# A change to a kernel

A Trainium2 kernel in Tile for eight cores. Each change is traced through the code before it is run; then its result is given, and at the end why.

## The inputs

From the reference program:

~~~python
kernel_name = 'mk_sandwich_d1_jaxref_r4_7a4c79'
_drawn_inputs = setup_float32
def setup_float32(seed: int=0):
    np.random.seed(seed)
    _w = jnp.asarray
    def _L0_attn_setup():
        import jax, jax.numpy as jnp
        import numpy as np
        B, N, D = (8, 256, 256)
        H = 16
        HD = D // H
        key = jax.random.key(0)
        ks = jax.random.split(key, 5)
        s = 0.02
        return {'x': jax.random.normal(ks[0], (B, N, D), dtype=jnp.float32), 'w_attn': jax.random.normal(ks[1], (D, 3 * D), dtype=jnp.float32) * s, 'b_attn': jnp.zeros((3 * D,), dtype=jnp.float32), 'w_proj': jax.random.normal(ks[2], (D, D), dtype=jnp.float32) * s, 'b_proj': jnp.zeros((D,), dtype=jnp.float32)}
    _L0_attn_in = _L0_attn_setup()
    def _L0_ffn_setup():
        import jax, jax.numpy as jnp
        import numpy as np
        D_IN, D_HID = (256, 1024)
        def _ternary(key, shape):
            return jax.random.randint(key, shape, -1, 2).astype(jnp.float32)
        def _tlin(x, w, s):
            return jnp.einsum('bsi,oi->bso', x, w) * s
        key = jax.random.key(0)
        ks = jax.random.split(key, 12)
        inv = lambda fan: 1.0 / np.sqrt(fan).astype(np.float32)
        return {'x': jax.random.normal(ks[0], (4, 512, D_IN), dtype=jnp.float32), 'w1_w': _ternary(ks[1], (D_HID, D_IN)), 'w1_s': jax.random.uniform(ks[2], (D_HID,), dtype=jnp.float32) * inv(D_IN), 'w2_w': _ternary(ks[3], (D_HID, D_IN)), 'w2_s': jax.random.uniform(ks[4], (D_HID,), dtype=jnp.float32) * inv(D_IN), 'h1_w': _ternary(ks[5], (D_HID, D_HID)), 'h1_s': jax.random.uniform(ks[6], (D_HID,), dtype=jnp.float32) * inv(D_HID), 'h2_w': _ternary(ks[7], (D_HID, D_HID)), 'h2_s': jax.random.uniform(ks[8], (D_HID,), dtype=jnp.float32) * inv(D_HID), 'w3_w': _ternary(ks[9], (D_IN, D_HID)), 'w3_s': jax.random.uniform(ks[10], (D_IN,), dtype=jnp.float32) * inv(D_HID)}
    _L0_ffn_in = _L0_ffn_setup()
    _d = {'L0_attn_x': _L0_attn_in['x'], 'L0_attn_w_attn': _L0_attn_in['w_attn'], 'L0_attn_b_attn': _L0_attn_in['b_attn'], 'L0_attn_w_proj': _L0_attn_in['w_proj'], 'L0_attn_b_proj': _L0_attn_in['b_proj'], 'L0_ffn_w1_w': _L0_ffn_in['w1_w'], 'L0_ffn_w1_s': _L0_ffn_in['w1_s'], 'L0_ffn_w2_w': _L0_ffn_in['w2_w'], 'L0_ffn_w2_s': _L0_ffn_in['w2_s'], 'L0_ffn_h1_w': _L0_ffn_in['h1_w'], 'L0_ffn_h1_s': _L0_ffn_in['h1_s'], 'L0_ffn_h2_w': _L0_ffn_in['h2_w'], 'L0_ffn_h2_s': _L0_ffn_in['h2_s'], 'L0_ffn_w3_w': _L0_ffn_in['w3_w'], 'L0_ffn_w3_s': _L0_ffn_in['w3_s']}
    _x0 = _d['L0_attn_x']
    _d['L0_attn_x'] = jax.random.normal(jax.random.fold_in(jax.random.key(0), 1), (1, 4096, 256), dtype=_x0.dtype)
    del _x0
    return _d
def setup_float32(seed=0):
    import zlib
    import numpy as np
    out = dict(_drawn_inputs(seed))
    spreads = {'L0_attn_b_attn': (0.0, 0.1), 'L0_attn_b_proj': (0.0, 0.1)}
    factors = {}
    for name, (base, spread) in spreads.items():
        noise = np.random.default_rng([zlib.crc32(name.encode()), seed]).standard_normal(out[name].shape)
        drawn = base * np.exp(spread * noise) if base else spread * noise
        out[name] = jnp.asarray(drawn.astype(out[name].dtype))
    for name, factor in factors.items():
        out[name] = (out[name] * factor).astype(out[name].dtype)
    return out
def setup_inputs():
    return {k: jnp.asarray(v).astype(jnp.bfloat16) for k, v in setup_float32(0).items()}
~~~

## The kernel

This version passes the check below.

~~~python
import numpy as np
import ml_dtypes
from contextlib import ExitStack
import concourse.bass as bass
from concourse import mybir
BF = mybir.dt.bfloat16
F32 = mybir.dt.float32
ACT = mybir.ActivationFunctionType
ALU = mybir.AluOpType
ENG = mybir.EngineType
CORES = ("core_a", "core_b", "hbm")
GROUPS = [list(range(8))]
D = 256
EPS = 1e-5
CHUNKS = [(0, 256), (256, 384), (384, 512)]
BUDGET = 2048
SAFE_SCORE = 60.0
SAFE_ROW = (SAFE_SCORE * 4.0 / 257.0) ** 2 / 16.0
END = "end"
HOLD = "hold"
LOCK = "lock"
def input_shard_spec():
    return {
        "L0_ffn_w1_w": (CORES, None),
        "L0_ffn_w2_w": (CORES, None),
        "L0_ffn_h1_w": (CORES, None),
        "L0_ffn_h2_w": (CORES, None),
        "L0_ffn_w3_w": (None, CORES),
        "L0_ffn_w1_s": (CORES,),
        "L0_ffn_w2_s": (CORES,),
        "L0_ffn_h1_s": (CORES,),
        "L0_ffn_h2_s": (CORES,),
    }
def _masks():
    k = np.arange(128)[:, None]
    jj = np.arange(16)[None, :]
    return np.stack([(k <= 8 * jj + r) for r in range(8)]).astype(ml_dtypes.bfloat16)
def _slack():
    return (8 * np.arange(128)[:, None] + 7 - np.arange(1032)[None, :]).astype(np.float32)
PACKED = (0,)
def _stream():
    out, cur, fill = [], [], 0
    for ci, (c0, c1) in enumerate(CHUNKS):
        d0, d1 = c0 // 16, c1 // 16
        kbs = [0] + list(range(max(d0, 1), d1)) + list(range(1, d0))
        total = sum(c1 - max(c0, 16 * kb) for kb in kbs)
        cap = 512 if ci in PACKED else -(-total // (-(-total // 512) * 16)) * 16
        for Q in range(4):
            if cur and ci not in PACKED:
                out.append((cur, fill))
                cur, fill = [], 0
            for kb in kbs:
                lo = max(c0, 16 * kb)
                if kb == 0 and cur and fill + c1 - c0 > cap:
                    out.append((cur, fill))
                    cur, fill = [], 0
                while lo < c1:
                    n = min(c1 - lo, cap - fill)
                    cur.append((ci, Q, kb, lo, n, fill, kb == 0 and lo == c0, kb == kbs[-1], kb == kbs[-1] and lo + n == c1))
                    fill += n
                    lo += n
                    if fill == cap:
                        out.append((cur, fill))
                        cur, fill = [], 0
    if cur:
        out.append((cur, fill))
    return out
def kernel(tc, ins, outs):
    nc = tc.nc
    x = ins["L0_attn_x"]
    out = outs[0]
    pid = nc.sync.partition_id()
    iddram = nc.inline_tensor(np.eye(128).astype(ml_dtypes.bfloat16), name="kident")
    mdram = nc.inline_tensor(_masks(), name="kmasks")
    bdram = nc.inline_tensor(np.kron(np.eye(8), np.ones((16, 16))).astype(ml_dtypes.bfloat16), name="kblk")
    fdram = nc.inline_tensor(_slack(), name="kslack")
    with ExitStack() as es:
        P1 = es.enter_context(tc.tile_pool(name="persist", bufs=1))
        PW = es.enter_context(tc.tile_pool(name="work", bufs=3))
        PP = es.enter_context(tc.tile_pool(name="probs", bufs=6))
        OP = es.enter_context(tc.tile_pool(name="psO", bufs=1, space=bass.MemoryType.PSUM))
        MP = es.enter_context(tc.tile_pool(name="psM", bufs=1, space=bass.MemoryType.PSUM))
        eS = ExitStack()
        SP = eS.enter_context(tc.tile_pool(name="psS", bufs=3, space=bass.MemoryType.PSUM))
        e0 = ExitStack()
        P0 = e0.enter_context(tc.tile_pool(name="early", bufs=1))
        def st(nm="s"):
            return SP.tile([128, 2, 512], F32, tag="s", name=nm)
        def mt(nm):
            return MP.tile([128, 512], F32, tag="m", name=nm)[:]
        def ot():
            return OP.tile([128, 512], F32, tag="po", name="po")
        xkv = P0.tile([128, 4, D], BF, name="xkv")
        nc.sync.dma_start(out=xkv[:], in_=x[0].rearrange("(c t p) d -> c p t d", c=8, p=128)[bass.ds(pid, 1)].rearrange("o p t d -> (o p) t d"))
        xq = P1.tile([128, 4, D], BF, name="xq")
        nc.sync.dma_start(out=xq[:], in_=x[0].rearrange("(t p r) d -> r p t d", r=8, p=128)[bass.ds(pid, 1)].rearrange("o p t d -> (o p) t d"))
        dmask = P1.tile([128, 16], BF, name="dmask")
        nc.sync.dma_start(out=dmask[:], in_=mdram[bass.ds(pid, 1)].rearrange("o p f -> (o p) f"))
        wa = P0.tile([128, 2, 768], BF, name="wa")
        nc.scalar.dma_start(out=wa[:], in_=ins["L0_attn_w_attn"][:, :].rearrange("(c p) f -> p c f", p=128))
        ba = P0.tile([1, 768], BF, name="ba")
        nc.scalar.dma_start(out=ba[:], in_=ins["L0_attn_b_attn"][:].unsqueeze(0))
        ident = P1.tile([128, 128], BF, name="ident")
        nc.scalar.dma_start(out=ident[:], in_=iddram[:, :])
        blk = P0.tile([128, 128], BF, name="blk")
        nc.scalar.dma_start(out=blk[:], in_=bdram[:, :])
        wraw = P0.tile([128, 2816], BF, name="wraw")
        nc.sync.dma_start(out=wraw[:, 0:256], in_=ins["L0_ffn_w1_w"][:, :])
        nc.sync.dma_start(out=wraw[:, 256:512], in_=ins["L0_ffn_w2_w"][:, :])
        nc.sync.dma_start(out=wraw[:, 512:1536], in_=ins["L0_ffn_h1_w"][:, :])
        nc.sync.dma_start(out=wraw[:, 1536:2560], in_=ins["L0_ffn_h2_w"][:, :])
        nc.sync.dma_start(out=wraw[:, 2560:2816].rearrange("p (a i) -> p a i", a=2), in_=ins["L0_ffn_w3_w"][:, :].rearrange("(a p) i -> p a i", p=128))
        wp = P1.tile([128, 4, D], BF, name="wp")
        scol = P0.tile([128, 6], BF, name="scol")
        scf = P0.tile([128, 6], F32, name="scf")
        diag = P0.tile([128, 6, 128], BF, name="diag")
        vaug = [P1.tile([128, 32, 8, 32], BF, name=f"vaug{o}") for o in range(2)]
        qT = P1.tile([128, 4, 512], BF, name="qT")
        kown = P0.tile([128, 4, 512], BF, name="kown")
        vown = P0.tile([128, 2, 4, 128], BF, name="vown")
        wown = P0.tile([128, 2816], BF, name="wown")
        kall = P1.tile([128, 4, 8, 512], BF, name="kall")
        vall = [P0.tile([128, 8, 512], BF, name=f"vall{o}") for o in range(2)]
        wall = P1.tile([128, 8, 2816], BF, name="wall")
        two_ones = float(np.array([0x3F803F80], np.uint32).view(np.float32)[0])
        ALL = slice(0, 128)
        def ln_stats(src_list, parts=None):
            n = len(src_list)
            parts = parts or [ALL] * n
            r = parts[0] if n == 1 else ALL
            st6 = PW.tile([128, n, 6], F32, tag="st6", name="st6")
            mv = PW.tile([128, n, 2], F32, tag="mv", name="mv")
            if any(p != r for p in parts):
                nc.vector.memset(mv[:], 1.0)
            for i, s in enumerate(src_list):
                nc.vector.bn_stats(st6[parts[i], i, :], s)
            for i, s in enumerate(src_list):
                nc.vector.bn_aggr(mv[parts[i], i, :], st6[parts[i], i, :])
            ve = PW.tile([128, n], F32, tag="ve", name="ve")
            nc.vector.tensor_scalar(ve[r], mv[r, :, 1], EPS, None, ALU.add)
            rs = PW.tile([128, n], F32, tag="rs", name="rs")
            nc.gpsimd.tensor_tensor(rs[r], ve[r], mhalf[r, 0:n], op=ALU.pow)
            return mv, rs
        def normalize(dst, src, mv, rs, t, eng=None, r=ALL):
            (eng or nc.vector).tensor_scalar(dst, src, mv[r, t, 0:1], rs[r, t:t + 1], ALU.subtract, ALU.mult)
        mhalf = P1.tile([128, 8], F32, name="mhalf")
        mxq = P1.tile([128, 2], F32, name="mxq")
        ones = P1.tile([1, 128], BF, name="ones")
        warm = P1.tile([128, 128], BF, name="warm")
        wqk = P0.tile([128, 2, 2, 16, 32], BF, name="wqk")
        brow = P0.tile([1, 2, 16, 32], BF, name="brow")
        bcol = P0.tile([128, 2, 4], F32, name="bcol")
        onec = P0.tile([128, 1], BF, name="onec")
        bq4 = P0.tile([128, 4], F32, name="bq4")
        flag = P0.tile([1, 1], mybir.dt.int32, name="flag")
        xT = {}
        def spin(n, late=False):
            if n == 0:
                return
            pw = ot()[:] if late else mt("spin")
            for _ in range(n):
                nc.tensor.matmul(pw[:, 0:128], lhsT=warm[:], rhs=warm[:], start=True, stop=True)
        xnt = {}
        def norm(nm, src, mv, rs):
            xnt[nm] = []
            for t in range(4):
                xn = PW.tile([128, D], BF, tag="xn", name="xn", bufs=4)
                normalize(xn[:], src[:, t, :], mv, rs, t)
                xnt[nm].append(xn)
        def trans(nm, h, eng):
            if h == 0:
                xT[nm] = P0.tile([128, 2, 512], BF, name="xT_" + nm)
            ps = st()
            pt = ps[:].rearrange("p a b -> p (a b)").bitcast(BF)
            for i in range(2):
                for c in range(2):
                    nc.tensor.transpose(pt[:, 256 * i + 128 * c:256 * i + 128 * c + 128], xnt[nm][2 * h + i][:, 128 * c:128 * c + 128], ident[:])
            o_ = xT[nm][:, :, 256 * h:256 * h + 256].rearrange("p c (i f) -> p i c f", i=2)
            i_ = pt[:, 0:512].rearrange("p (i c f) -> p i c f", i=2, c=2)
            if eng == "s":
                nc.scalar.copy(o_, i_)
            else:
                nc.vector.tensor_copy(o_, i_)
        def qk(which, nm, Q, dst, eng):
            ps = st()
            for h in range(2):
                for c in range(2):
                    nc.tensor.matmul(ps[:, 0, 256 * h:256 * h + 256], lhsT=wqk[:, which, c, 4 * Q:4 * Q + 4, :].rearrange("p h d -> p (h d)"), rhs=xT[nm][:, c, 256 * h:256 * h + 256], start=(c == 0), stop=(c == 1))
            b = bcol[:, which, Q:Q + 1]
            if which == 0 and eng == "v":
                nc.vector.tensor_scalar(dst, ps[:, 0, :], b, 0.25, ALU.add, ALU.mult)
            elif which == 0:
                nc.scalar.activation(dst, ps[:, 0, :], ACT.Identity, bias=bq4[:, Q:Q + 1], scale=0.25)
            elif eng == "v":
                nc.vector.tensor_scalar(dst, ps[:, 0, :], b, None, ALU.add)
            else:
                nc.scalar.activation(dst, ps[:, 0, :], ACT.Identity, bias=b)
        def vproj(tt):
            ps = st()
            for i in range(2):
                t = 2 * tt + i
                for c in range(2):
                    nc.tensor.matmul(ps[:, i, 0:256], lhsT=xT["kv"][:, c, 128 * t:128 * t + 128], rhs=wa[:, c, 512:768], start=(c == 0), stop=(c == 1))
            (nc.vector.tensor_copy if tt else nc.scalar.copy)(vown[:, :, 2 * tt:2 * tt + 2, :].rearrange("p o t f -> p t o f"), ps[:, :, 0:256].rearrange("p t (o f) -> p t o f", o=2))
        with tc.manual_schedule(engines={ENG.PE, ENG.Activation, ENG.DVE, ENG.Pool}):
            nc.vector.memset(warm[:], 0.0)
            nc.vector.memset(ones[:], 1.0)
            nc.vector.memset(mhalf[:], -0.5)
            nc.vector.memset(onec[:], 1.0)
            nc.vector.memset(brow[:], 0.0)
            nc.vector.memset(brow[:, 1, :, 16:17], 1.0)
            nc.gpsimd.memset(wqk[:], 0.0)
            for o in range(2):
                nc.gpsimd.memset(vaug[o][:].rearrange("p k h d -> p (k h) d")[:, :, 16:32].bitcast(F32), two_ones)
            spin(38)
            nc.scalar.copy(brow[:, :, :, 0:16], ba[:, 0:512].rearrange("p (t h d) -> p t h d", t=2, d=16))
            for c in range(2):
                nc.scalar.copy(wqk[:, :, c, :, 0:16], wa[:, c, 0:512].rearrange("p (t h d) -> p t h d", t=2, d=16))
            pg = ot()[:].rearrange("p (a b) -> p a b", a=2)
            for which in range(2):
                for o in range(2):
                    f0 = 256 * which + 128 * o
                    dst = pg[:, which, 128 * o:128 * o + 128]
                    for c in range(2):
                        nc.tensor.matmul(dst, lhsT=wa[:, c, f0:f0 + 128], rhs=wa[:, c, f0:f0 + 128], start=(c == 0), stop=False)
                    nc.tensor.matmul(dst, lhsT=ba[:, f0:f0 + 128], rhs=ba[:, f0:f0 + 128], start=False, stop=True)
            pb = st()
            for which in range(2):
                for Q in range(4):
                    nc.tensor.matmul(pb[:, 0, 4 * which + Q:4 * which + Q + 1], lhsT=brow[:, which, 4 * Q:4 * Q + 4, :].rearrange("p h d -> p (h d)"), rhs=ones[:, 0:1], start=True, stop=True)
            nc.scalar.copy(bcol[:].rearrange("p w q -> p (w q)"), pb[:, 0, 0:8])
            nc.scalar.mul(bq4[:], pb[:, 0, 0:4], 0.25)
            spin(18)
            mvk, rsk = ln_stats([xkv[:, t, :] for t in range(4)])
            mvq, rsq = ln_stats([xq[:, t, :] for t in range(4)])
            norm("kv", xkv, mvk, rsk)
            trans("kv", 0, "s")
            spin(6)
            trans("kv", 1, "s")
            spin(9)
            norm("q", xq, mvq, rsq)
            qk(1, "kv", 0, kown[:, 0, :], "s")
            gq = P0.tile([128, 256], F32, name="gq")
            nc.vector.tensor_tensor(gq[:].rearrange("p (o f) -> p o f", o=2), pg[:, 0, 0:256].rearrange("p (o f) -> p o f", o=2), blk[:].unsqueeze(1).broadcast_to([128, 2, 128]), op=ALU.mult)
            gg = P0.tile([128, 256], F32, name="gg")
            nc.vector.tensor_tensor(gg[:], gq[:], pg[:, 1, 0:256], op=ALU.mult)
            gr = P0.tile([128, 2], F32, name="gr")
            nc.vector.tensor_reduce(gr[:], gg[:].rearrange("p (o f) -> p o f", o=2), axis=mybir.AxisListType.X, op=ALU.add)
            okf = P0.tile([128, 2], BF, name="okf")
            nc.vector.tensor_scalar(okf[:], gr[:], SAFE_ROW, None, ALU.is_le)
            trans("q", 0, "s")
            vproj(0)
            trans("q", 1, "v")
            vproj(1)
            pf = st()
            for o in range(2):
                nc.tensor.matmul(pf[0:1, 0, 0:1], lhsT=okf[:, o:o + 1], rhs=onec[:], start=(o == 0), stop=(o == 1))
            nc.vector.tensor_copy(flag[:], pf[0:1, 0, 0:1])
            qk(0, "q", 0, qT[:, 0, :], "v")
            qk(1, "kv", 1, kown[:, 1, :], "v")
            qk(0, "q", 1, qT[:, 1, :], "s")
            qk(1, "kv", 2, kown[:, 2, :], "v")
            qk(0, "q", 2, qT[:, 2, :], "s")
            last_t = CHUNKS[-1][0] // 128
            nc.vector.tensor_copy(mxq[:, 0:1], mvq[:, last_t, 0:1])
            nc.vector.tensor_scalar(mxq[:, 1:2], mvq[:, last_t, 1:2], EPS, None, ALU.add)
            nsafe = nc.values_load(flag[0:1, 0:1], min_val=0, max_val=256)
            qk(1, "kv", 3, kown[:, 3, :], "v")
            qk(0, "q", 3, qT[:, 3, :], "s")
        order = [("k", 0), ("v", 0), ("k", 1), ("k", 2), ("v", 1), ("k", 3)]
        with tc.collective(replica_groups=GROUPS, shared_outs=[kall[:]] + [t[:] for t in vall], sems=6) as cc:
            for i, (nm, a) in enumerate(order):
                dst = kall[:, a] if nm == "k" else vall[a][:]
                src = kown[:, a, :] if nm == "k" else vown[:, a, :, :].rearrange("p a f -> p (a f)")
                cc.remote_dma_broadcast_einops(dst, src, remote_sem=cc.sems[i], repeat="R p f -> S p R f")
            for i, (nm, a) in enumerate(order):
                cc.wait_inc(cc.sems[i], 16, acquire=[kall[:, a] if nm == "k" else vall[a][:]])
        with tc.If(nsafe < 256, preferred_fallthrough_block=False):
            slack = wqk[:].rearrange("p a c h d -> p (a c h d)").bitcast(F32)
            pen = wown[:, 0:2048].bitcast(F32)
            sm = xT["kv"][:].rearrange("p c f -> p (c f)").bitcast(F32)
            mneg = xT["q"][:, 0, 0:128]
            mx = PW.tile([128, 8], F32, tag="mx", name="mx", bufs=1)
            mm1 = PW.tile([128, 1], F32, tag="mm1", name="mm1", bufs=1)
            rowm = PW.tile([128, 4], F32, tag="rowm", name="rowm", bufs=1)
            nc.vector.memset(rowm[:], 0.0)
            for p in range(4):
                nc.vector.memset(rowm[32 * p:32 * p + 32, p:p + 1], 1.0)
            qz = [xT["q"][:, 1, 128 * p:128 * p + 128] for p in range(4)]
            tcol = PW.tile([128, 4], F32, tag="tcol", name="tcol", bufs=1)
            nc.sync.dma_start(out=slack, in_=fdram[:, bass.ds(7 - pid, 1024)])
            for t in range(4):
                nc.vector.memset(tcol[:, t:t + 1], 1024.0 * t)
            nc.vector.memset(mneg, 0.0)
            qv = qT[:].rearrange("p q (t f) -> p (q t) f", t=4)
            with tc.For_i(0, 4, 1) as Q:
                with tc.For_i(0, 4, 1) as t:
                    qd = qv[:, bass.ds(4 * Q + t, 1), :].rearrange("p o f -> p (o f)")
                    for p in range(4):
                        nc.vector.tensor_scalar(qz[p], qd, rowm[:, p:p + 1], None, ALU.mult)
                    for g in range(4):
                        nc.vector.tensor_scalar(pen, slack, tcol[:, bass.ds(t, 1)], -1024.0 * g, ALU.add, ALU.add)
                        nc.vector.tensor_scalar(pen, pen, 0.0, 1e30, ALU.min, ALU.mult)
                        for p in range(4):
                            ps = st()
                            for i in range(2):
                                nc.tensor.matmul(ps[:, i, :], lhsT=qz[p], rhs=kall[:, bass.ds(Q, 1), 2 * g + i, :].rearrange("p o f -> p (o f)"), start=True, stop=True)
                            for i in range(2):
                                nc.vector.tensor_tensor(sm, ps[:, i, :], pen[:, 512 * i:512 * i + 512], op=ALU.add)
                                nc.vector.tensor_reduce(mx[:, 4 + i:5 + i], sm, axis=mybir.AxisListType.X, op=ALU.max)
                            if g == 0:
                                nc.vector.tensor_tensor(mx[:, p:p + 1], mx[:, 4:5], mx[:, 5:6], op=ALU.max)
                            else:
                                nc.vector.tensor_tensor(mx[:, 6:7], mx[:, 4:5], mx[:, 5:6], op=ALU.max)
                                nc.vector.tensor_tensor(mx[:, p:p + 1], mx[:, p:p + 1], mx[:, 6:7], op=ALU.max)
                    for p in range(4):
                        nc.vector.tensor_scalar(mneg[:, 32 * p + 16:32 * p + 17], mx[:, p:p + 1], -1.0, None, ALU.mult)
                    ps = st()
                    pt = ps[:].rearrange("p a b -> p (a b)").bitcast(BF)
                    nc.tensor.transpose(pt[:, 0:128], mneg, ident[:])
                    nc.vector.tensor_tensor(qd, qd, pt[:, 0:128], op=ALU.add)
        nc.gpsimd.memset(wp[:], 0.0)
        for p in range(4):
            nc.sync.dma_start(out=wp[32 * p:32 * p + 16, :, :], in_=ins["L0_attn_w_proj"][:, :].rearrange("(q p d) f -> p d q f", p=4, d=16)[p])
        nc.sync.dma_start(out=wp[16:17, 0, :], in_=ins["L0_attn_b_proj"][:].unsqueeze(0))
        bv = P0.tile([128, 4], BF, name="bv")
        nc.gpsimd.memset(bv[:], 0.0)
        for p in range(4):
            nc.sync.dma_start(out=bv[32 * p:32 * p + 16, :], in_=ins["L0_attn_b_attn"][512:768].rearrange("(q p d) -> p d q", p=4, d=16)[p], allow_slow_non_contiguous=True)
        nc.sync.dma_start(out=bv[16:17, 0:1], in_=onec[0:1, 0:1])
        brow2 = brow[:, 0].rearrange("p h d -> p (h d)").rearrange("p (i f) -> p i f", i=2)
        for i, nm in enumerate(["w1_s", "w2_s", "h1_s", "h2_s"]):
            nc.sync.dma_start(out=scol[:, i:i + 1], in_=ins["L0_ffn_" + nm][:].unsqueeze(1), allow_slow_non_contiguous=True)
        nc.sync.dma_start(out=scol[:, 4:6], in_=ins["L0_ffn_w3_s"][:].rearrange("(a p) -> p a", p=128), allow_slow_non_contiguous=True)
        def vcopy(o, r0, r1):
            nc.vector.tensor_copy(vaug[o][:, 4 * r0:4 * r1, :, 0:16], vall[o][:, r0:r1, :].rearrange("p r (t h d) -> p (r t) h d", h=8, d=16))
        def setup():
            nc.vector.tensor_copy(scf[:], scol[:])
            nc.vector.tensor_scalar(scf[:, 1:2], scf[:, 1:2], 0.5, None, ALU.mult)
            for i in range(6):
                nc.vector.tensor_scalar(diag[:, i, :], ident[:], scf[:, i:i + 1], None, ALU.mult)
            kind = [0] * 2 + [1] * 2 + [2] * 8 + [3] * 8 + [4, 5]
            for g in range(0, 22, 4):
                n = min(4, 22 - g)
                pt = mt("wt")
                for i in range(g, g + n):
                    nc.tensor.matmul(pt[:, 128 * (i - g):128 * (i - g) + 128], lhsT=wraw[:, 128 * i:128 * i + 128], rhs=diag[:, kind[i], :], start=True, stop=True)
                nc.vector.tensor_copy(wown[:, 128 * g:128 * g + 128 * n], pt[:, 0:128 * n])
                yield END
            for r in range(0, 4, 2):
                vcopy(1, r, r + 2)
                yield END
            for o in range(2):
                for r in (4, 6):
                    vcopy(o, r, r + 2)
                    yield END
            for c in range(2):
                h = slice(128 * c, 128 * c + 128)
                ps = mt("bp")
                for Q in range(4):
                    nc.tensor.matmul(ps[0:1, 0:128], lhsT=bv[:, Q:Q + 1], rhs=wp[:, Q, h], start=(Q == 0), stop=(Q == 3))
                nc.vector.tensor_copy(brow2[:, 0, h], ps[0:1, 0:128])
                nc.vector.tensor_tensor(brow2[:, 1, h], ps[0:1, 0:128], brow2[:, 0, h], op=ALU.subtract)
                if c == 0:
                    yield END
            for i in range(2):
                nc.sync.dma_start(out=wp[16 + i:17 + i, 0, :], in_=brow2[:, i, :])
        shuf = [16 + (i % 16) for i in range(32)]
        rows = [[(t, slice(max(c0, 128 * t) - 128 * t, min(c1, 128 * t + 128) - 128 * t)) for t in range(c0 // 128, -(-c1 // 128))] for c0, c1 in CHUNKS]
        x1s = [P1.tile([128, len(a), D], F32, name=f"x1_{i}") for i, a in enumerate(rows)]
        aT = [P1.tile([128, 4, c1 - c0], BF, name=f"aT{i}") for i, (c0, c1) in enumerate(CHUNKS)]
        ofins = [P1.tile([128, len(a), D], BF, name=f"ofin{i}") for i, a in enumerate(rows)]
        class Tl:
            pass
        def make_tiles():
            ts = []
            for pieces, w in _stream():
                for pp in range(2):
                    t = Tl()
                    t.pieces, t.w, t.pp = pieces, w, pp
                    ts.append(t)
            return ts
        po_of = {}
        later = []
        def emit_S(t):
            t.s = st()
            for (_, Q, kb, lo, n, off, *_) in t.pieces:
                for i in range(2):
                    p = 2 * t.pp + i
                    nc.tensor.matmul(
                        t.s[:, i, off:off + n],
                        lhsT=kall[32 * p:32 * p + 32, Q, kb // 4, 128 * (kb % 4):128 * (kb % 4) + 128],
                        rhs=qT[32 * p:32 * p + 32, Q, lo:lo + n],
                        start=True, stop=True, tile_position=(32 * p, 0))
        def emit_E(t):
            t.pr = PP.tile([128, 2, 512], BF, tag="pr", name="pr")
            nc.scalar.activation(t.pr[:, :, 0:t.w], t.s[:, :, 0:t.w], ACT.Exp)
            for (_, _, kb, lo, n, off, *_) in t.pieces:
                a, b = max(lo, 16 * kb), min(lo + n, 16 * kb + 16)
                if a < b:
                    v = t.pr[:, :, off + a - lo:off + b - lo]
                    nc.vector.tensor_tensor(v, v, dmask[:, a - 16 * kb:b - 16 * kb].unsqueeze(1).broadcast_to([128, 2, b - a]), op=ALU.mult)
        def finish_heads(ci, Q):
            w = CHUNKS[ci][1] - CHUNKS[ci][0]
            end = ci == len(CHUNKS) - 1 and Q == 3
            po = po_of[ci, Q]
            oc = po
            if not end:
                oc = PW.tile([128, 256], F32, tag="oc", name="oc", bufs=2)
                nc.vector.tensor_copy(oc[:, 0:w], po[:, 0:w])
            rb = PW.tile([128, 256], F32, tag="rb", name="rb", bufs=2)
            nc.vector.stream_shuffle(rb[:, 0:w], oc[:, 0:w], shuf)
            def scale(a, b):
                nc.vector.reciprocal(rb[:, a:b], rb[:, a:b])
                nc.vector.tensor_tensor(aT[ci][:, Q, a:b], oc[:, a:b], rb[:, a:b], op=ALU.mult)
            if end:
                scale(0, w)
            else:
                later.extend(lambda a=a: scale(a, min(a + 128, w)) for a in range(0, w, 128))
        def emit_PV(ta, t, pieces):
            for k, (ci, Q, kb, lo, n, off, first, kend, done_) in enumerate(pieces):
                c0 = CHUNKS[ci][0]
                if first:
                    po_of[ci, Q] = ot()
                for p in range(4):
                    nc.tensor.matmul(
                        po_of[ci, Q][32 * p:32 * p + 32, lo - c0:lo - c0 + n],
                        lhsT=vaug[Q // 2][:, kb, 4 * (Q % 2) + p, :],
                        rhs=(ta, t)[p // 2].pr[:, p % 2, off:off + n],
                        start=first, stop=done_, tile_position=(0, 32 * p))
                if done_:
                    finish_heads(ci, Q)
                    if Q == 3 and ci < len(CHUNKS) - 1:
                        queue.append([ci, ffn(ci, False), 0])
                    return pieces[k + 1:]
            return []
        def ffn(ci, last):
            c0, c1 = CHUNKS[ci]
            w = c1 - c0
            nt = len(rows[ci])
            x1, ofin = x1s[ci], ofins[ci]
            pr = [r for _, r in rows[ci]]
            xqr = [xq[r, t, :] for t, r in rows[ci]]
            cl = [slice(128 * t + r.start - c0, 128 * t + r.stop - c0) for t, r in rows[ci]]
            def bank(nm):
                return tb(nm, last) if last or tail else mt(nm)
            def mm(dst, lhsT, rhs, k, n, pos=None):
                nc.tensor.matmul(dst, lhsT=lhsT, rhs=rhs, start=(k == 0), stop=(k == n - 1), **({"tile_position": (0, pos)} if pos is not None else {}))
            def rowmm(dst, t, lhsT, rhs, k, n):
                mm(dst[pr[t], 256 * t:256 * t + 256], lhsT, rhs, k, n, None if pr[t] == ALL else pr[t].start)
            def copy_rows(dst, src, eng):
                full = [t for t in range(nt) if pr[t] == ALL]
                if full:
                    eng(dst[:, 0:len(full), :], src[:, 0:256 * len(full)].rearrange("p (t f) -> p t f", t=len(full)))
                for t in range(nt):
                    if pr[t] != ALL:
                        eng(dst[pr[t], t, :], src[pr[t], 256 * t:256 * t + 256])
            ysb = None if last else PL.tile([128, nt, D], F32, tag=f"z{ci}", name="ysb", bufs=1)
            if not last:
                for _ in range(nt + 1):
                    yield -2
            if not last:
                yield LOCK
            py = bank("py")
            for t in range(nt):
                for Q in range(4):
                    if last and Q == 3:
                        yield -4
                    yield 256
                    rowmm(py, t, aT[ci][:, Q, cl[t]], wp[:, Q, :], Q, 4)
            if last:
                ysb = py[:, 0:256 * nt].rearrange("p (t f) -> p t f", t=nt)
            else:
                copy_rows(ysb, py, nc.vector.tensor_copy)
                yield END
            mv, rs = ln_stats([ysb[pr[t], t, :] for t in range(nt)], pr)
            yield -6 if last else -2
            eng = nc.vector if last else nc.gpsimd
            for t in range(nt):
                yn = PW.tile([128, D], F32, tag="ynl" if last else "yn", name="yn", bufs=1 if last else 2)
                r = pr[t]
                if last:
                    sm = PW.tile([128, 4], F32, tag="smal", name="sm", bufs=1)
                    nc.vector.scalar_tensor_tensor(yn[r], ysb[r, t, :], mv[r, t, 0:1], xqr[t], ALU.subtract, ALU.mult, accum_out=sm[r, 0:1])
                    nc.vector.tensor_scalar(sm[r, 1:2], sm[r, 0:1], 2.0 / D, None, ALU.mult)
                    nc.vector.tensor_scalar(yn[r], ysb[r, t, :], mv[r, t, 0:1], None, ALU.subtract)
                    nc.vector.scalar_tensor_tensor(sm[r, 2:3], mv[r, t, 1:2], rs[r, t:t + 1], sm[r, 1:2], ALU.mult, ALU.add)
                    nc.vector.scalar_tensor_tensor(sm[r, 3:4], sm[r, 2:3], rs[r, t:t + 1], mxq[r, 1:2], ALU.mult, ALU.add)
                    nc.vector.tensor_scalar(sm[r, 3:4], sm[r, 3:4], EPS, None, ALU.max)
                    rs2 = PW.tile([128, 1], F32, tag="rs2", name="rs2", bufs=1)
                    nc.gpsimd.tensor_tensor(rs2[r], sm[r, 3:4], mhalf[r, 0:1], op=ALU.pow)
                    nc.vector.scalar_tensor_tensor(x1[r, t, :], yn[r], rs[r, t:t + 1], xqr[t], ALU.mult, ALU.add)
                else:
                    normalize(yn[r], ysb[r, t, :], mv, rs, t, eng, r)
                    eng.tensor_tensor(x1[r, t, :], yn[r], xqr[t], op=ALU.add)
            for _ in range(0 if last else nt):
                yield -2
            if last:
                mv, rs = mxq[:].unsqueeze(1), rs2
            else:
                mv, rs = ln_stats([x1[pr[t], t, :] for t in range(nt)], pr)
            yield -7 if last else -2
            x2T = PL.tile([128, 2, w], BF, name=f"x2T{ci}")
            xns = []
            for t in range(nt):
                xn = PW.tile([128, D], BF, tag="xn", name="xn", bufs=4)
                normalize(xn[pr[t]], x1[pr[t], t, :], mv, rs, t, eng, pr[t])
                xns.append(xn)
            if last:
                calm.append(True)
            if not last:
                yield -2
                yield -3
            if not last:
                yield LOCK
            pt = bank("pt").bitcast(BF)
            for t in range(nt):
                for c in range(2):
                    yield 128
                    nc.tensor.transpose(pt[:, w * c + cl[t].start:w * c + cl[t].stop], xns[t][pr[t], 128 * c:128 * c + 128], ident[pr[t], pr[t]])
            nc.vector.tensor_copy(x2T[:], pt[:, 0:2 * w].rearrange("p (c f) -> p c f", c=2))
            yield -1 if last else END
            if last:
                hts = [PP.tile([128, 8, w], BF, tag="pr", name=f"hl{i}") for i in range(3)]
            else:
                hts = [PL.tile([128, 8, w], BF, tag=f"h{ci}", bufs=3, name=f"h{ci}_{i}") for i in range(2)]
            h0 = hts[1]
            G = 256 // w
            if last:
                for R0 in range(0, 8, G):
                    pu = [bank("pu"), bank("pv")]
                    for i in range(2):
                        for r in range(G):
                            for c in range(2):
                                yield w
                                mm(pu[i][:, r * w:r * w + w], wall[:, R0 + r, 256 * i + 128 * c:256 * i + 128 * c + 128], x2T[:, c, :], c, 2)
                    u, u2 = [a[:, 0:G * w].rearrange("p (r f) -> p r f", r=G) for a in pu]
                    g = PW.tile([128, G, w], F32, tag="gg", name="g", bufs=2)
                    nc.scalar.activation(g[:], u, ACT.Tanh, scale=0.5)
                    v = PW.tile([128, G, w], BF, tag="vv", name="v", bufs=3)
                    nc.scalar.copy(v[:], u2)
                    gb = PW.tile([128, G, w], BF, tag="gb", name="gb", bufs=3)
                    nc.vector.scalar_tensor_tensor(gb[:], g[:], 1.0, u, ALU.add, ALU.mult)
                    if R0:
                        nc.vector.tensor_tensor(h0[:, R0 - G:R0, :], prev[0][:], prev[1][:], op=ALU.mult)
                    prev = (gb, v)
                nc.vector.tensor_tensor(h0[:, 8 - G:8, :], prev[0][:], prev[1][:], op=ALU.mult)
                yield -4
            else:
                g = hts[0]
                rpb = min(4, 512 // w)
                nr = rpb // 2
                pre = PL.tile([128, 8, 2, w], BF, name=f"pre{ci}")
                def tanh(R):
                    nc.scalar.activation(g[:, R:R + 2 * nr, :], pre[:, R:R + 2 * nr, 0, :], ACT.Tanh, scale=0.5)
                def gate(R):
                    v = slice(R, R + 2 * nr)
                    nc.vector.scalar_tensor_tensor(pre[:, v, 0, :], g[:, v, :], 1.0, pre[:, v, 0, :], ALU.add, ALU.mult)
                    nc.vector.tensor_tensor(h0[:, v, :], pre[:, v, 0, :], pre[:, v, 1, :], op=ALU.mult)
                for R0 in range(0, 8, nr):
                    if R0 >= 3 * nr and R0 // nr % 2:
                        tanh(R0 - 3 * nr)
                    if R0 >= 4 * nr and R0 // nr % 2 == 0:
                        gate(R0 - 4 * nr)
                    yield LOCK
                    pu = bank("pu")
                    for r in range(nr):
                        for i in range(2):
                            o = (2 * r + i) * w
                            for c in range(2):
                                yield w
                                mm(pu[:, o:o + w], wall[:, R0 + r, 256 * i + 128 * c:256 * i + 128 * c + 128], x2T[:, c, :], c, 2)
                    nc.vector.tensor_copy(pre[:, R0:R0 + nr, :, :].rearrange("p r i f -> p (r i f)"), pu[:, 0:2 * nr * w])
                    yield END
                gate(8 - 4 * nr)
                yield -2
                tanh(8 - 2 * nr)
                yield -2
                gate(8 - 2 * nr)
                yield -2
            src = h0
            for li in range(2):
                if last:
                    dst = hts[2 - 2 * li]
                    for R0 in range(0, 8, G):
                        ph = bank("ph")
                        for R in range(R0, R0 + G):
                            for k in range(8):
                                b = 512 + 1024 * li + 128 * k
                                yield w
                                mm(ph[:, w * (R - R0):w * (R - R0) + w], wall[:, R, b:b + 128], src[:, k, :], k, 8)
                        nc.scalar.activation(dst[:, R0:R0 + G, :], ph[:, 0:G * w].rearrange("p (r f) -> p r f", r=G), ACT.Gelu)
                        yield END
                else:
                    dst = PL.tile([128, 8, w], BF, tag=f"h{ci}", bufs=3, name=f"h{li + 1}_{ci}")
                    prh = pre[:].rearrange("p r i f -> p (r i f)").rearrange("p (l r f) -> p l r f", l=2, r=8)[:, li]
                    kept = 0
                    for R0 in range(0, 8, rpb):
                        yield LOCK
                        ph = bank("ph")
                        for r in range(rpb):
                            R = R0 + r
                            for k in range(8):
                                b = 512 + 1024 * li + 128 * k
                                yield w
                                mm(ph[:, r * w:r * w + w], wall[:, R, b:b + 128], src[:, k, :], k, 8)
                        if tail:
                            if kept:
                                nc.scalar.activation(dst[:, 0:kept], prh[:, 0:kept], ACT.Gelu)
                                kept = 0
                            nc.scalar.activation(dst[:, R0:R0 + rpb, :], ph[:, 0:rpb * w].rearrange("p (r f) -> p r f", r=rpb), ACT.Gelu)
                        else:
                            nc.vector.tensor_copy(prh[:, R0:R0 + rpb, :], ph[:, 0:rpb * w].rearrange("p (r f) -> p r f", r=rpb))
                            kept = R0 + rpb
                        yield END
                    if (ci, li) == (0, 1) and kept:
                        held.append((dst, prh))
                        while held:
                            yield HOLD
                    else:
                        both = len(held)
                        for d, p in held:
                            nc.scalar.activation(d[:], p, ACT.Gelu)
                        held.clear()
                        if kept:
                            nc.scalar.activation(dst[:], prh, ACT.Gelu)
                        yield -20 if both else -12 if kept else -7
                src = dst
            z = None if last else PL.tile([128, nt, D], F32, tag=f"z{ci}", name="z", bufs=1)
            if not last:
                yield LOCK
            pz = bank("pz") if last else mt("pz")
            for t in range(nt):
                for k in range(8):
                    yield 256
                    rowmm(pz, t, src[:, k, cl[t]], wall[:, k, 2560:2816], k, 8)
            if last:
                z = pz[:, 0:256 * nt].rearrange("p (t f) -> p t f", t=nt)
            else:
                copy_rows(z, pz, nc.scalar.copy if tail else nc.vector.tensor_copy)
                yield END
            mv, rs = ln_stats([z[pr[t], t, :] for t in range(nt)], pr)
            for t in range(nt):
                if not last:
                    yield -1
                while near and not calm and not last:
                    yield HOLD
                zn = PW.tile([128, D], F32, tag="ynl" if last else "yn", name="zn", bufs=1 if last else 2)
                r = pr[t]
                if last:
                    nc.vector.tensor_scalar(zn[r], z[r, t, :], mv[r, t, 0:1], None, ALU.subtract)
                    nc.vector.scalar_tensor_tensor(ofin[r, t, :], zn[r], rs[r, t:t + 1], x1[r, t, :], ALU.mult, ALU.add)
                else:
                    normalize(zn[r], z[r, t, :], mv, rs, t, eng, r)
                    eng.tensor_tensor(ofin[r, t, :], zn[r], x1[r, t, :], op=ALU.add)
            yield END
        def gather(ci):
            oall = PL.tile([128, 8, len(rows[ci]), D], BF, name=f"oall{ci}")
            if ci == len(CHUNKS) - 1:
                ((t, r),) = rows[ci]
                parts = [(a, a + 32, 0, 1) for a in range(r.start, r.stop, 32)]
            elif any(r != ALL for _, r in rows[ci]):
                parts = [(r.start, r.stop, i, i + 1) for i, (t, r) in enumerate(rows[ci])]
            else:
                parts = [(0, 128, 0, len(rows[ci]))]
            with tc.collective(replica_groups=GROUPS, shared_outs=[oall[min(p[0] for p in parts):max(p[1] for p in parts)]], sems=len(parts)) as cc:
                for i, (a, b, u, v) in enumerate(parts):
                    cc.remote_dma_broadcast_einops(oall[a:b, :, u:v, :].rearrange("p r t d -> p r (t d)"), ofins[ci][a:b, u:v, :].rearrange("p t d -> p (t d)"), remote_sem=cc.sems[i], repeat="R p f -> S p R f")
                for i, (a, b, u, v) in enumerate(parts):
                    cc.wait_inc(cc.sems[i], 16, acquire=[oall[a:b, :, u:v, :]])
            for i, (a, b, u, v) in enumerate(parts):
                for t in range(u, v):
                    (nc.scalar if i % 2 else nc.sync).dma_start(out=out[0].rearrange("(t p r) d -> t p r d", p=128, r=8)[rows[ci][t][0], a:b], in_=oall[a:b, :, t, :])
        tail = []
        turn = [0, 0]
        def tb(nm, last):
            turn[last] += 1
            return TP.tile([128, 512], F32, tag=f"t{(1 + turn[1]) % 6 if last else turn[0] % 2}", name=nm)[:]
        held = []
        calm = []
        near = []
        owner = [None]
        tiles = make_tiles()
        n = len(tiles)
        queue = [[None, setup(), 0]]
        done = []
        def advance(e, budget, pe):
            while True:
                if e[2] is LOCK:
                    if not pe:
                        return "blocked", budget
                    if owner[0] is not None:
                        return HOLD, budget
                    owner[0] = e
                    e[2] = 0
                elif e[2]:
                    if not pe:
                        return "blocked", budget
                    if budget < e[2]:
                        return "spent", budget
                    budget -= e[2]
                    e[2] = 0
                try:
                    r = next(e[1])
                except StopIteration:
                    done.append(e[0])
                    queue.remove(e)
                    return "done", budget
                if r is LOCK:
                    e[2] = LOCK
                    continue
                if r is END or r is HOLD:
                    if r is END and owner[0] is e:
                        owner[0] = None
                    return r, budget
                if r <= 0:
                    return -r, budget
                e[2] = r
        def keep_clock(n):
            if n:
                sp = mt("hold")
                for _ in range(n):
                    nc.tensor.matmul(sp, lhsT=warm[:], rhs=wall[:, 0, 0:512], start=True, stop=True)
        def run_bg(budget):
            pe, idle = True, 0
            for e in sorted(queue, key=lambda e: e is not owner[0]):
                r, budget = advance(e, budget, pe)
                if r in ("end", "spent"):
                    pe = False
                elif r == HOLD:
                    idle = max(idle, 2)
                elif r not in ("done", "blocked"):
                    idle = max(idle, r)
            if owner[0] is None and (pe or idle >= 7):
                keep_clock(min(idle, int(budget) // 512 if idle < 7 else idle + 3))
        def step(j):
            if j >= n - 6:
                near.append(True)
            emit_E(tiles[j])
            emit_E(tiles[j + 1])
            if j == 0:
                vcopy(0, 0, 2)
                vcopy(0, 2, 4)
            for f in later[:1]:
                f()
            del later[:1]
            if j + 2 < n:
                emit_S(tiles[j + 2])
                emit_S(tiles[j + 3])
            rest = []
            if j >= 2:
                rest = emit_PV(tiles[j - 2], tiles[j - 1], tiles[j - 1].pieces)
            if 4 <= j < n - 2:
                run_bg(BUDGET if j < n - 4 else BUDGET // 2)
            if rest:
                emit_PV(tiles[j - 2], tiles[j - 1], rest)
        MANUAL = {ENG.PE, ENG.Activation, ENG.DVE}
        j = 0
        with tc.manual_schedule(engines=MANUAL):
            emit_S(tiles[0])
            emit_S(tiles[1])
            while queue:
                step(j)
                j += 2
        with tc.collective(replica_groups=GROUPS, shared_outs=[wall[:]], sems=1) as cc:
            cc.remote_dma_broadcast_einops(wall[:], wown[:], remote_sem=cc.sems[0], repeat="R p f -> S p R f")
            cc.wait_inc(cc.sems[0], 16, acquire=[wall[:]])
        e0.close()
        PL = es.enter_context(tc.tile_pool(name="late", bufs=1, reuse_waits="tile"))
        with tc.manual_schedule(engines=MANUAL | {ENG.Pool}):
            while j < n:
                step(j)
                j += 2
            emit_PV(tiles[n - 2], tiles[n - 1], tiles[n - 1].pieces)
            eS.close()
            TP = es.enter_context(tc.tile_pool(name="psT", bufs=1, space=bass.MemoryType.PSUM, reuse_waits="tile"))
            tail.append(True)
            fill = list(queue)
            e = [len(CHUNKS) - 1, ffn(len(CHUNKS) - 1, True), 0]
            queue.append(e)
            while e in queue:
                r, _ = advance(e, 1e9, True)
                if r == "done":
                    break
                n512 = 0 if r == "end" else r
                left = 512 * n512
                pe = n512 > 0
                for f in fill:
                    while f in queue:
                        k, left = advance(f, left, pe)
                        if k != "end" or left < 512:
                            break
                spin(int(left) // 128, True)
            while queue:
                run_bg(1e9)
        for ci in range(len(CHUNKS)):
            gather(ci)
~~~

## The check

Each version is built for the chip and then run in the instruction-level simulator with its race detector on. The run must end, and the outputs must be finite and agree with the reference within bounds. A version can fail by a data race, a semaphore race, a deadlock, NaN or inf, wrong values, a read of memory that it has not written, or a refusal by the build. The simulator fills memory that was never written with NaN and refuses most reads of bytes that still belong to an earlier tile. Tile gives a tile its slot at its first write; tiles of one tag take their slots in the order in which the code first writes them, while other ready work may be reordered; a deadlock over slots is found when the kernel is built. The race detector takes semaphore waits and drains, with what follows from them, as order. Queue order serves between TensorE's matmuls and transposes, except in the row-tile case below; on another engine it does not order a compute instruction's write after an earlier compute instruction's read, whatever the distance. It also counts as data races, when nothing orders them, two engines on one PSUM bank and 32-partition quadrant, reads included; two matmuls from different row tiles of one tiling mode into one bank and quadrant; and two Pool instructions in which different Q7 cores both read or both write the same 16 partitions, the cores being counted from each operand's start partition. A wait on an engine's compute instruction covers its earlier compute instructions. Most reads of SBUF or PSUM bytes last written under another tensor's name are refused, padding included.

## Change 1, to the kernel above

~~~diff
--- before.py
+++ after.py
@@ -37,7 +37,7 @@
     return np.stack([(k <= 8 * jj + r) for r in range(8)]).astype(ml_dtypes.bfloat16)
 def _slack():
     return (8 * np.arange(128)[:, None] + 7 - np.arange(1032)[None, :]).astype(np.float32)
-PACKED = (0,)
+PACKED = (0,1)
 def _stream():
     out, cur, fill = [], [], 0
     for ci, (c0, c1) in enumerate(CHUNKS):
@@ -675,7 +675,7 @@
         turn = [0, 0]
         def tb(nm, last):
             turn[last] += 1
-            return TP.tile([128, 512], F32, tag=f"t{(1 + turn[1]) % 6 if last else turn[0] % 2}", name=nm)[:]
+            return TP.tile([128, 512], F32, tag=f"t{2 + turn[1] % 4 if last else turn[0] % 2}", name=nm)[:]
         held = []
         calm = []
         near = []
~~~

### Trace

1. Hunk 1: `PACKED = (0,1)` changes `_stream` for chunk 1 (columns 256 to 384). The cap becomes 512 and the flush at each Q goes, so pieces, offsets and the tile count alter; that moves the `s`, `pr` and `po` tiles and background timing. Hunk 2: in `tb` the last chunk's PSUM tags become `2 + turn[1] % 4`, that is t2 to t5; other chunks keep t0 and t1.

2. Stream for chunk 0. A Q totals 2176 columns. Q0 ends at fill 128, Q1 at 256, Q2 at 384; Q3's kb 0 needs 384+256 > 512 and flushes. Q3 then ends at fill 128 in group 17. That remainder formerly flushed at chunk 1; now it stays.

3. Stream for chunk 1. A Q totals 128+576+1920 = 2624. Starting from fill 128 the Qs end at 192 (group 22), 256 (27), 320 (32) and 384 (37). At each start, fill+128 is at most 448, so kb 0 is never split and `first` covers all 128 columns with `start=True`. Chunk 2 is not packed, so `if cur and ci not in PACKED` flushes group 37 at width 384. Groups: 38+32 = 70, n = 140 against 148.

4. Does a mixed group mix up chunks? Each piece carries its ci; `c0 = CHUNKS[ci][0]` and `po_of[ci, Q]` are per piece, and `emit_S` reads `qT` by absolute `lo`. Bank i of an `s` tile receives only row tile 32*(2*pp+i), so no two row tiles meet in a bank. The diagonal mask uses `off + a - lo`, which holds for split pieces.

5. Does `emit_PV` lose pieces after `done_`? It returns `pieces[k + 1:]` and `step` emits them once. A remainder is under 512 columns, less than a Q, so it has no second `done_`. `po` has one buffer: `finish_heads` emits the DVE copy to `oc` before the next `ot()` is written, and later scaling reads `oc`.

6. Is `vaug` filled early enough? `setup` takes 14 background calls, j=4 to j=30. Chunk 1 first reaches PV at step 18 (j=36), and `ffn(0)` enters there too, after `PL` and the `wall` broadcast exist. The first loop ends as before.

7. Is `aT` scaled before `ffn` reads? Chunk 0 leaves two entries in `later`, drained at steps 19 and 20; three -2 yields delay the read to step 21. Chunk 1 leaves one entry, drained at step 39; its read comes later still.

8. Background with four fewer steps. `ffn(0)` enters at step 18: py at call 4, pt at 11, eight gates at 12 to 19, li=0 at 23 to 30, -7 at 31 (step 48), li=1 at 32 to 39, HOLD at step 57. `ffn(1)` enters at step 38, obtains LOCK at step 48, then pt at 57, gates 58 to 61, pauses 62 to 64, li=0 from 65. Step 68, the last call, has 1024, so `ffn(1)` enters the tail mid-bank as owner with `kept` = 4.

9. Does that hang? The open `ph` is in bank `m`, which `keep_clock` uses only with no owner. The fill loop finishes it; `if tail: if kept:` runs Gelu on `prh[:, 0:kept]`, already written by DVE, then on the rest. The else branch clears `held`, freeing `ffn(0)`. Its z waits on `near and not calm`, and the last chunk appends to `calm`. `queue` therefore empties.

10. Slots of `mv` and `rs` (three): simultaneous holders are at most the two waiting z statistics and one of the last chunk's. After `calm`, `ffn(0)` advances without PE at each tail call, long before the last z. No cycle.

11. Tail banks. Last: py t3, pt t4, pairs (t5,t2), (t3,t4), (t5,t2), (t3,t4), then ph round the four. py's final reads, the lines that write `yn` from `ysb`, precede pair 2's reuse of t3; each pair's tanh, copy and `scalar_tensor_tensor` reads are emitted before that pair's tags recur. Former sharing of t0 and t1 with other chunks disappears. Six tags at one bank each, plus `po` and `m`, make eight banks, the PSUM total in the Trainium skill. Tile waits cover reuse of the closed `psS` banks through `reuse_waits="tile"`.

12. The attention's arithmetic is unchanged apart from the order in which columns are grouped. The riskiest new access is `ffn(1)` finishing li=0 across the tail boundary; `if kept:` closes it. The forecast is a pass.

Verdict before the run: it passes the check (chance of passing: 88 in 100).

### Result

The version passed the check.

## Why change 1 passed

A near version deadlocked:

~~~text
concourse.bass_interp.DeadlockException: Deadlock detected!
Tile pv_4783 (needed by I-4788, InstMatmult from kernel.py::448) is waiting for a slot of tag 't1' of pool 'psT' (bufs=1); all of that tag's slots are held by ph_4728.
If the tiles on a line above must be live at the same time, raise bufs= for their tag or give some of them another tag.
Core 0, ins I-4789, InstMatmult from kernel.py::448 deadlocked waiting for instruction I-4788, InstMatmult from kernel.py::448 to start in instruction I-4789
Core 0, ins I-4790, InstMatmult from kernel.py::448 deadlocked waiting for instruction I-4789, InstMatmult from kernel.py::448 to start in instruction I-4790
[cut]
~~~

From that version to this one:

~~~diff
--- before.py
+++ after.py
@@ -676,5 +676,5 @@
         def tb(nm, last):
             turn[last] += 1
-            return TP.tile([128, 512], F32, tag=f"t{(1 + turn[1]) % 6 if last else turn[0] % 2}", name=nm)[:]
+            return TP.tile([128, 512], F32, tag=f"t{2 + turn[1] % 4 if last else turn[0] % 2}", name=nm)[:]
         held = []
         calm = []
~~~

The weak place is the tail, where `left` can run out inside a bank of a filler chunk, so that its `ph` stays open while the last chunk goes on. Recounted, `ffn(1)` enters the tail with 3072 of 4096 columns of its second first-layer bank done, in tag `m`. It finishes that at the `-4` pause. `ffn(0)` then takes the lock for `pz`. At the `-7` pause `ffn(1)` opens its first tail bank, t1 by `turn[0] % 2`, and gets 2560 columns; the `-1` pause adds 512. So 1024 columns and the Gelu are still to be emitted when the last chunk starts its four pairs, which contain no pause.

With `(1 + turn[1]) % 6` those pairs take t4 and t5, then t0 and t1. The second `pv` needs t1, held by `ph_4728`, whose remaining matmuls stand behind `pv` in the manual TensorE order. The message names exactly this tag and holder. With `2 + turn[1] % 4` the last chunk uses only t2 to t5, so it never waits for a half-filled filler bank. The rule comes from the code (one slot per tag, PE under `manual_schedule`) and the message.

On a chip. No chip run of this version is shown, and a pass in the simulator leaves that open.

The trace in hindsight. The forecast was right. Step 11 decided it with "Former sharing of t0 and t1 with other chunks disappears", but did not see that this sharing was fatal with the new packing. Step 9 closed the bank open at the tail's start, which lies in `m`; the next one, second-layer `ph` in t1, was not followed. Step 12 therefore named the lesser risk. Step 8 is false in "-7 at 31": `tail` is empty, so `kept` is 8 and `held` is empty, giving `-12`; the lock at step 48 is unaffected. The other counts hold: 70 groups, n = 140, and 3072 of 4096 columns done. The run settles the doubts about `held`, `calm` and the statistics slots in the simulator.

To carry over. When a change to packing shifts how much background work is left for a tail that interleaves two generators in a manual TensorE order, check whether one can be paused inside a PSUM bank whose single-slot tag the other writes before the pause ends.
